# A change to a kernel

A Trainium2 kernel in raw Bass. Each change is traced through the code before it is run; then its result is given, and at the end why.

## The inputs

The reference program's inputs, by name, type and shape:

~~~text
x: float32 [2, 1024, 256]
ctx_1024: float32 [2, 77, 256]
mask_BxS2_bf1: bool [2, 77]
mask_Bx1x1xS2_ik0: int32 [2, 1, 1, 77]
L0_attn_Wq: float32 [256, 256]
L0_attn_Wk: float32 [256, 256]
L0_attn_Wv: float32 [256, 256]
L0_attn_Wo: float32 [256, 256]
L0_attn_W_down_kv: float32 [256, 64]
L0_attn_W_up_k: float32 [64, 256]
L0_attn_W_up_v: float32 [64, 256]
L0_xattn_Wq: float32 [256, 256]
L0_xattn_bq: float32 [256]
L0_xattn_Wk: float32 [256, 256]
L0_xattn_bk: float32 [256]
L0_xattn_Wv: float32 [256, 256]
L0_xattn_bv: float32 [256]
L0_xattn_Wo: float32 [256, 256]
L0_xattn_bo: float32 [256]
L0_ffn_w1: float32 [1024, 256]
L0_ffn_b1: float32 [1024]
L0_ffn_w2: float32 [256, 1024]
L0_ffn_b2: float32 [256]
L1_attn_Wq: float32 [256, 256]
L1_attn_bq: float32 [256]
L1_attn_Wk: float32 [256, 256]
L1_attn_bk: float32 [256]
L1_attn_Wv: float32 [256, 256]
L1_attn_bv: float32 [256]
L1_attn_Wo: float32 [256, 256]
L1_attn_bo: float32 [256]
L1_attn_random_matrix: float32 [16, 64]
L1_xattn_Wq: float32 [256, 256]
L1_xattn_bq: float32 [256]
L1_xattn_Wk: float32 [256, 256]
L1_xattn_bk: float32 [256]
L1_xattn_Wv: float32 [256, 256]
L1_xattn_bv: float32 [256]
L1_xattn_Wo: float32 [256, 256]
L1_xattn_bo: float32 [256]
L1_ffn_Wg: float32 [256, 8]
L1_ffn_bg: float32 [8]
L1_ffn_W1: float32 [8, 256, 1024]
L1_ffn_b1: float32 [8, 1024]
L1_ffn_W2: float32 [8, 1024, 256]
L1_ffn_b2: float32 [8, 256]
~~~

## The kernel

This version passes the check below. Parts that the changes do not touch are left out, as marked.

~~~python
from contextlib import ExitStack
import numpy as np
import concourse.bass as bass
from concourse import mybir
F32 = mybir.dt.float32
F32R = mybir.dt.float32r
BF16 = mybir.dt.bfloat16
U32 = mybir.dt.uint32
U8 = mybir.dt.uint8
I32 = mybir.dt.int32
ALU = mybir.AluOpType
ACT = mybir.ActivationFunctionType
AX = mybir.AxisListType.X
P = 128
B, S, D, H = 2, 1024, 256, 16
HD = D // H
T = B * S
KD = D // P
HP = P // HD
NT = T // P
TPG = 4
NG = NT // TPG
G = TPG * P
QT = S // P
C = 77
# ... lines 26 to 29 left out
E = 8
SLOT_TILES = 2 * NT + E - 1
# ... lines 32 to 36 left out
def wait(eng, sem, value):
    if isinstance(value, int) and value <= 0:
        return
    eng.wait_ge(sem, value)
class Steps:
    def __init__(self, eng, sem, start=0):
        self.eng, self.sem, self.n = eng, sem, start
# ... lines 44 to 46 left out
    def wait(self):
        self.eng.wait_ge(self.sem, self.n)
class Core:
    def __init__(self, nc):
        self.nc, self.block = nc, 0
        self.sems, self.zeroed = [], []
    def sb(self, ctx, name, shape, dt=F32):
        return ctx.enter_context(self.nc.sbuf_tensor(f"{name}_sb", list(shape), dt))
    def sem(self, name):
        self.sems.append(self.nc.alloc_semaphore(name=f"b{self.block}_{name}"))
        return self.sems[-1]
# ... lines 58 to 71 left out
        self.started = True
    def wait(self, eng):
        eng.wait_ge(self.done, 16 * len(self.copies))
def clear_slots(k, pool, zeros_set):
# ... lines 76 to 82 stand in the diff
    return w, [(w[n][:, :, :], d[n].rearrange("(k p) n -> p k n", p=P)) for n in names]
def load_tokens(k, d):
    nc = k.nc
    k.next_block()
    x_in, small_in = k.sem("x_in"), k.sem("small_in")
    with nc.Block() as block:
        @block.sync
        def _(sp):
            for g in range(NG):
                b, q = divmod(g * TPG, QT)
                sp.dma_start(k.x[:, g * TPG:(g + 1) * TPG, :],
                             d["x"][b, q * P:(q + TPG) * P, :].rearrange("(t p) n -> p t n", p=P)).then_inc(x_in, 16)
            sp.dma_start(k.ident[:, :], d["c_ident"]).then_inc(small_in, 16)
            sp.dma_start(k.hmask[:, :], d["c_hmask"]).then_inc(small_in, 16)
            sp.wait_ge(x_in, NG * 16)
            sp.wait_ge(small_in, 2 * 16)
def normalise(k, loads, keep=None):
# ... lines 100 to 102 left out
    xn_ready, turned, xt_done, loaded = k.sem("xn_ready"), k.sem("turned"), k.sem("xt_done"), k.sem("loaded")
    with ExitStack() as c, nc.Block() as block:
# ... lines 105 to 107 left out
        std = k.sb(c, f"std{sid}", [P, NT])
        std2 = k.sb(c, f"std2{sid}", [P, NT])
        rstd = k.sb(c, f"rstd{sid}", [P, NT])
# ... lines 111 to 117 stand in the diff
                sp.dma_start(dst, src).then_inc(loaded, 16)
            wait(sp, loaded, 16 * len(loads))
        @block.vector
        def _(dve):
# ... lines 122 to 129 left out
            dve.tensor_scalar(var[:, :], mv[:, :, 1], LN_EPS, None, ALU.add).then_inc(var_ready, 1)
# ... lines 131 to 141 left out
            for t in range(NT):
# ... lines 143 to 145 left out
                dve.tensor_scalar(xn(t), k.x[:, t, :], mv[:, t, 0:1], rstd[:, t:t + 1],
                                  ALU.subtract, ALU.mult).then_inc(xn_ready, 1)
        @block.scalar
        def _(act):
            act.wait_ge(var_ready, 1)
            act.activation(std[:, :], var[:, :], ACT.Sqrt).then_inc(std_ready, 1)
            for g in range(NG):
                act.wait_ge(turned, g + 1)
                for kd in range(KD):
                    act.activation(k.xt[:, kd, g * G:(g + 1) * G], k.ps[:, 2 * (g % 2) + kd, :],
                                   ACT.Copy).then_inc(xt_done, 1)
        @block.tensor
        def _(pe):
            for g in range(NG):
                wait(pe, xt_done, KD * (g - 1))
                for j in range(TPG):
                    pe.wait_ge(xn_ready, g * TPG + j + 1)
                    for kd in range(KD):
                        last = pe.transpose(k.ps[:, 2 * (g % 2) + kd, j * P:(j + 1) * P],
                                            xn(g * TPG + j)[:, kd * P:(kd + 1) * P], k.ident[:, :])
                last.then_inc(turned, 1)
def project_out(k, w, bias, attn):
# ... lines 168 to 171 left out
    out_ready, added = k.sem("out_ready"), k.sem("added")
    with ExitStack() as c, nc.Block() as block:
# ... lines 174 to 177 left out
        def _(sp):
            if bias is not None:
                sp.dma_start(bb[:, :], bias.partition_broadcast(P)).then_inc(bias_in, 16)
        @block.gpsimd
        def _(pool):
            if bias is not None:
                pool.wait_ge(bias_in, 16)
                for t in range(NT):
                    pool.tensor_tensor(k.x[:, t, :], k.x[:, t, :], bb[:, :], ALU.add).then_inc(biased, 1)
        @block.tensor
        def _(pe):
# ... lines 189 to 196 left out
            for g in range(NG):
                if g + 1 < NG:
                    turn(g + 1)
                for j in range(TPG):
# ... lines 201 to 203 left out
                    wait(pe, added, t - TPG + 1)
# ... lines 205 to 209 left out
        def _(act):
            for g in range(NG):
                act.wait_ge(turned, g + 1)
                wait(act, out_ready, (g - 1) * TPG)
                for kd in range(KD):
                    act.activation(at[:, kd, g % 2, :], k.ps[:, 2 * (g % 2) + kd, :], ACT.Copy).then_inc(at_done, 1)
        @block.vector
        def _(dve):
            for t in range(NT):
                if bias is not None:
                    dve.wait_ge(biased, t + 1)
                dve.wait_ge(out_ready, t + 1)
                dve.tensor_tensor(k.x[:, t, :], k.x[:, t, :], k.ps[:, 4 + t % TPG, 0:D], ALU.add).then_inc(added, 1)
                if t > 0:
                    dve.wait_ge(added, t)
                    dve.bn_stats(k.stats[:, t - 1, :], k.x[:, t - 1, :])
            dve.wait_ge(added, NT)
            dve.bn_stats(k.stats[:, NT - 1, :], k.x[:, NT - 1, :])
        k.stats_known = True
def latent_projections(k, v_heads, q_scratch, k_scratch):
# ... lines 230 to 237 left out
    stored = [k.sem(f"stored{s}") for s in range(4)]
    scale = 1.0 / 16.0
    NP = NG * 2 * KD
    with ExitStack() as c, nc.Block() as block:
# ... lines 242 to 251 left out
        def _(pe):
# ... lines 253 to 266 left out
            for g in range(NG):
                rows = slice(g * G, (g + 1) * G)
# ... lines 269 to 293 left out
        def _(dve):
            own = Steps(dve, bound_own)
            dve.tensor_tensor(wsum[:, :, :], k.w["wk_t"][:, :, :], k.w["wv_t"][:, :, :], ALU.add).then_inc(wsum_ready, 1)
            dve.wait_ge(wkv_ready, 1)
            dve.tensor_copy(wkv[:, :, :], k.ps[:, 7, 0:KD * L].rearrange("p (m n) -> p m n", m=KD)).then_inc(wkv_done, 1)
            for g in range(NG):
                for n in range(4 * g, 4 * g + 4):
# ... lines 301 to 304 left out
                    dve.scalar_tensor_tensor(out=rest[:, s, :], in0=k.ps[:, s, :], scalar=scale if s < 2 else 1.0,
                                             in1=parts[:, s, 0, :], op0=ALU.mult, op1=ALU.subtract).then_inc(rest1_done, 1)
# ... lines 307 to 329 left out
        def _(act):
            def copy_latent(g):
                act.wait_ge(lat_ready, g + 1)
                act.activation(lat[:, g * G:(g + 1) * G], k.ps[0:L, 4, :], ACT.Copy).then_inc(lat_done, 1)
            copy_latent(0)
            for g in range(NG):
                for n in range(4 * g, 4 * g + 4):
                    s = n % 4
                    act.wait_ge(qk_ready, n + 1)
                    wait(act, stored[s], 16 * g)
# ... lines 340 to 354 left out
        def _(sp):
            for n in range(NP):
                g, s = divmod(n, 4)
                b, half = divmod(g, 2)
                m = s % 2
                scratch = q_scratch if s < 2 else k_scratch
                sp.wait_ge(part3_done, n + 1)
                sp.dma_start(scratch[:, b * D + m * P:b * D + (m + 1) * P, half * G:(half + 1) * G]
                             .rearrange("c p n -> p c n"), parts[:, s, :, :]).then_inc(stored[s], 16)
            for s in range(4):
                sp.wait_ge(stored[s], 16 * NG)
def latent_attention(k, v_heads, attn, decay, q_scratch, k_scratch):
# ... lines 367 to 376 left out
    zeroed, zeros_set = k.sem("zeroed"), k.sem("zeros_set")
    BODY = B
    NB = H
# ... lines 380 to 384 left out
    with ExitStack() as c, nc.Block() as block:
# ... lines 386 to 397 left out
        def bodies(eng, body):
            body(0, True, False)
            with eng.Fori(1, NB - 1) as i:
                body(i, False, False)
            body(NB - 1, False, True)
# ... lines 403 to 423 left out
        def _(sp):
            def body(i, first, last):
                for u in range(BODY):
                    wait(sp, scored, (i - 1) * TB + (u + 1) * QT if not first else 0)
# ... lines 428 to 443 left out
        def _(pool):
# ... lines 445 to 447 left out
            def body(i, first, last):
                for s in range(TB):
                    u, q = divmod(s, QT)
                    n = i * TB + s
                    if q == 0:
                        wait(pool, mixed, i * GB - GB + (u + 1) * (QT // TPG) if not first else 0)
# ... lines 454 to 457 left out
                    pool.tensor_tensor(shift[:, s % 8:s % 8 + 1], peak[:, s % 8:s % 8 + 1], minus[:, :],
                                       ALU.mult).then_inc(shifted, 1)
# ... lines 460 to 462 left out
        def _(pe):
# ... lines 464 to 482 left out
            def mix_part(i, gs, part):
                gn = i * GB + gs
                u = gs % GB // (QT // TPG)
                if part == 0:
                    for half in range(2):
                        pe.wait_ge(pt_done[half], (gn + 1) * TPG)
                    pe.wait_ge(v_staged, i * BODY + gs // (QT // TPG) + 1)
# ... lines 490 to 501 left out
            def step(i, s, due):
                if due(s - LAG):
                    turn(i, s - LAG)
                gs, part = divmod(s - TPG - LAG, TPG)
                if part < len(MIX_PARTS) and due(gs * TPG):
                    mix_part(i, gs, part)
                gs = s // TPG - 2
                if s % TPG == 2 and due(gs * TPG):
                    turn_mix(i, gs)
                if s < TB and not (i is NB or (i is NB - 1 and s >= TB - 2)):
                    scores(i, s + 2)
# ... lines 513 to 516 left out
        def _(dve):
            def weight(i, gs):
# ... lines 519 to 525 left out
                dve.tensor_tensor(
                    attn[:, u * QT + half * TPG:u * QT + (half + 1) * TPG, bass.ds((i + gs // GB) * HD, HD)],
                    k.ps[:, 7, 0:P].rearrange("p (t d) -> p t d", d=32)[:, :, 0:HD],
                    inv[:, gs % 2, :].unsqueeze(2).to_broadcast([P, TPG, HD]), ALU.mult).then_inc(weighted, 1)
# ... lines 530 to 556 left out
            def step(i, s, due):
                if i is not NB:
                    dve.wait_ge(scored, i * TB + s + 1)
                    fade(i, s, k.ps[:, 2 * (s % 2):2 * (s % 2) + 2, :].rearrange("p a n -> p (a n)"))
                trailing(i, s, due)
# ... lines 562 to 567 left out
        def _(act):
            def copy_mix(i, gs):
                gn = i * GB + gs
                act.wait_ge(mixed, gn + 1)
                wait(act, mix_turned, gn - 1)
                act.activation(mix[:, gs % 2, :], k.ps[:, 6, 0:P], ACT.Copy).then_inc(mix_copied, 1)
            def step(i, s, due):
                if due(s - LAG):
                    copy_half(act, i, s - LAG, 0)
                    if s % 2 == 0:
                        copy_half(act, i, s - LAG, 1)
                if i is not NB:
                    n = i * TB + s
                    act.wait_ge(shifted, n + 1)
                    wait(act, inverted, i * GB + s // TPG - 3)
                    act.activation(pr[:, s % 4, :], pr[:, s % 4, :], ACT.Exp, bias=shift[:, s % 8:s % 8 + 1],
                                   accum_out=sums[:, (s // TPG) % 4, s % 4:s % 4 + 1]).then_inc(exp_done, 1)
                gs = s // TPG - 2
                if s % TPG == 1 and due(gs * TPG):
                    copy_mix(i, gs)
            steps(act, step)
def cross_attention(k, attn, wq, wk, wv, bq, bk, bv, mask, fill, ctx_t, later):
    nc = k.nc
    k.next_block()
    loaded, own_sem = k.sem("loaded"), k.sem("own")
# ... lines 593 to 602 left out
    with ExitStack() as c, nc.Block() as block:
# ... lines 604 to 610 left out
        keep = k.sb(c, f"keep{sid}", [P, B * C])
# ... lines 612 to 624 left out
        def _(sp):
            sp.dma_start(ctx_sb[:, :, :], ctx_t.rearrange("(k p) n -> p k n", p=P)).then_inc(loaded, 16)
            sp.dma_start(bq_sb[:, :], bq).then_inc(loaded, 16)
            sp.dma_start(bk_sb[:, :], bk).then_inc(loaded, 16)
            sp.dma_start(bv_sb[:, :], bv.partition_broadcast(C)).then_inc(loaded, 16)
            sp.dma_start(mask_sb[:, :], mask.partition_broadcast(P)).then_inc(loaded, 16)
            sp.dma_start(fill_sb[:, :], fill).then_inc(loaded, 16)
            later.start(sp)
        @block.tensor
        def _(pe):
            pe.wait_ge(loaded, 6 * 16)
# ... lines 636 to 653 left out
            pe.wait_ge(q_done, KD * NG)
# ... lines 655 to 699 left out
        def _(dve):
            own = Steps(dve, own_sem)
            dve.wait_ge(loaded, 6 * 16)
# ... lines 703 to 716 left out
            for m in range(KD):
                own.did(dve.tensor_tensor(kt[:, m, :], kt[:, m, :], keep[:, :], ALU.mult))
            own.wait()
            for b in range(B):
                own.did(dve.tensor_tensor(va[:, b, :, 0:HD], k.ps[0:C, 6 + b, 0:D].rearrange("p (h d) -> p h d", d=HD),
                                          bv_sb[:, :].rearrange("p (h d) -> p h d", d=HD), ALU.add))
                for m in range(KD):
                    for h in range(HP):
                        last = dve.tensor_scalar(kbd[:, b, m, h, :], kt[:, m, b * C:(b + 1) * C],
                                                 k.hmask[:, h:h + 1], None, ALU.mult)
# ... lines 727 to 730 left out
            def weight(t):
                dve.wait_ge(mix_turned, t + 1)
# ... lines 733 to 739 stand in the diff
                dve.wait_ge(scored[half], t + 1)
                s = k.ps[:, half * HALF:(half + 1) * HALF, 0:HB * C].rearrange("p a (h n) -> p a h n", n=C)
# ... lines 742 to 744 left out
                dve.tensor_tensor(pr[:, t % 3, heads, :].rearrange("p (a h) n -> p a h n", h=HB), s,
                                  peak[:, t % 2, heads].rearrange("p (a h) -> p a h", h=HB).unsqueeze(3)
                                  .to_broadcast([P, HALF, HB, C]), ALU.subtract).then_inc(shifted[half], 1)
            for t in range(NT + 3):
# ... lines 749 to 751 left out
                if t >= 3:
                    weight(t - 3)
        @block.scalar
        def _(act):
# ... lines 756 to 770 left out
            act.wait_ge(loaded, 6 * 16)
# ... lines 772 to 795 left out
        def _(sp):
            raws.start(sp)
        @block.tensor
        def _(pe):
            pe.wait_ge(summed, 3)
            pe.matmul(k.ps[:, 0, 0:2], ones[:, :], part[:, :], start=True, stop=True).then_inc(totalled, 1)
        @block.scalar
        def _(act):
            raws.wait(act)
            for i in range(2):
                act.activation(tmp[i][:, :], raws.tiles[i][:, :], ACT.Abs, accum_out=part[:, i:i + 1]).then_inc(summed, 1)
        @block.vector
        def _(dve):
            own = Steps(dve, own_sem)
            dve.memset(ones[:, :], 1.0).then_inc(summed, 1)
            raws.wait(dve)
            dve.wait_ge(totalled, 1)
            own.did(dve.tensor_scalar(mean[:, :], k.ps[:, 0, 0:2], 1.0 / (F * D), 1e-5, ALU.mult, ALU.max))
            own.wait()
            own.did(dve.reciprocal(wsc[:, :], mean[:, :]))
            own.wait()
            own.did(dve.reciprocal(winvs[:, :], wsc[:, :]))
            for i in range(2):
                own.did(dve.tensor_scalar(tmp[i][:, :], raws.tiles[i][:, :], wsc[:, i:i + 1], ROUND, ALU.mult, ALU.add))
                own.wait()
                own.did(dve.tensor_scalar(raws.tiles[i][:, :], tmp[i][:, :], -ROUND, -1.0, ALU.add, ALU.max))
                own.wait()
                own.did(dve.tensor_scalar(quants[i], raws.tiles[i][:, :], 1.0, None, ALU.min))
            own.wait()
def ternary_ffn(k, w1q, w2q, winv, b1, b2):
    nc = k.nc
    k.next_block()
    loaded, biased = k.sem("loaded"), k.sem("biased")
# ... lines 829 to 834 left out
    hq_ready, h_turned, hqt_done, down_ready, added = (
        k.sem("hq_ready"), k.sem("h_turned"), k.sem("hqt_done"), k.sem("down_ready"), k.sem("added"))
    NF = F // 512
    normalised, x_squared = k.sem("normalised"), k.sem("x_squared")
    with ExitStack() as c, nc.Block() as block:
# ... lines 840 to 858 left out
        def _(sp):
            sp.dma_start(b1b[:, :], b1.partition_broadcast(P)).then_inc(loaded, 16)
            sp.dma_start(b2b[:, :], b2.partition_broadcast(P)).then_inc(loaded, 16)
# ... lines 862 to 887 left out
        def _(dve):
# ... lines 889 to 897 left out
            dve.tensor_scalar(var, mv[:, :, 1], LN_EPS, None, ALU.add).then_inc(var_ready, 1)
            dve.wait_ge(std_ready, 1)
            root(own, rstd, ss, var, scl, t1, std)
            for t in range(NT):
                dve.tensor_scalar(y[:, t, :], k.x[:, t, :], mv[:, t, 0:1], rstd[:, t:t + 1],
                                  ALU.subtract, ALU.mult).then_inc(normalised, 1)
# ... lines 904 to 908 left out
            dve.tensor_scalar(var, ss, 1.0 / D, LN_EPS, ALU.mult, ALU.add).then_inc(squared, 1)
# ... lines 910 to 912 left out
            def quantise_x(t):
# ... lines 914 to 917 left out
                dve.tensor_scalar(xq[:, t % 2, :], xr[:, t % 2, :], ROUND, -ROUND, ALU.add, ALU.add).then_inc(xq_ready, 1)
            quantise_x(0)
            quantise_x(1)
            dve.wait_ge(loaded, 32)
            for t in range(NT):
                dve.wait_ge(up_ready, t + 1)
                wait(dve, gelu_done, t - 1)
                dve.scalar_tensor_tensor(out=pre[:, t % 2, :], in0=k.ps[:, 2 + 2 * (t % 2):4 + 2 * (t % 2), :].rearrange("p a n -> p (a n)"),
                                         scalar=xinv[:, t:t + 1], in1=b1b[:, :], op0=ALU.mult, op1=ALU.add).then_inc(pre_ready, 1)
# ... lines 927 to 935 left out
            dve.tensor_scalar(var, ss2, 1.0 / F, LN_EPS, ALU.mult, ALU.add).then_inc(squared, 1)
# ... lines 937 to 939 left out
            def quantise_h(t):
# ... lines 941 to 944 left out
                dve.tensor_scalar(hq[:, t % 2, :], pre[:, t % 2, :], ROUND, -ROUND, ALU.add, ALU.add).then_inc(hq_ready, 1)
# ... lines 946 to 950 left out
            for t in range(NT):
# ... lines 952 to 954 left out
                dve.scalar_tensor_tensor(out=k.x[:, t, :], in0=k.ps[:, 6 + t % 2, 0:D], scalar=xinv[:, t:t + 1],
                                         in1=k.x[:, t, :], op0=ALU.mult, op1=ALU.add).then_inc(added, 1)
# ... lines 957 to 988 left out
        def _(pe):
# ... lines 990 to 1015 left out
            for t in range(NT):
                pe.wait_ge(hqt_done, t + 1)
                wait(pe, added, t - 1)
# ... lines 1019 to 1025 left out
def feature_attention(k, attn, wq, wk, wv, bq, bk, bv, random_matrix):
    nc = k.nc
    k.next_block()
    loaded, own_sem, operands_done = k.sem("loaded"), k.sem("own"), k.sem("operands_done")
# ... lines 1030 to 1040 left out
    with ExitStack() as c, nc.Block() as block:
# ... lines 1042 to 1055 left out
        def _(sp):
            sp.dma_start(bq_sb[:, :], bq).then_inc(loaded, 16)
            sp.dma_start(bk_sb[:, :], bk).then_inc(loaded, 16)
            sp.dma_start(bv_sb[:, :], bv.partition_broadcast(P)).then_inc(loaded, 16)
            for h in range(HP):
                sp.dma_start(r8[h * HD:(h + 1) * HD, :], random_matrix).then_inc(loaded, 16)
        @block.tensor
        def _(pe):
# ... lines 1064 to 1081 left out
            pe.wait_ge(loaded, 16 * (3 + HP))
# ... lines 1083 to 1120 left out
            for g in range(NG):
                pe.wait_ge(proj_done, KD * (NG + g + 1))
# ... lines 1123 to 1139 left out
        def _(act):
            def copy_proj(n):
# ... lines 1142 to 1145 left out
                elif g >= NG:
                    act.wait_ge(x_ready, KP - KD * TPG if g == NG else (KP if g == NG + 1 else KP + PAIRS * (g - NG - 1)))
                bias = bk_sb if g < NG else bq_sb
                act.activation(pj[:, g % 2, m, :], k.ps[:, 4 + m, :], ACT.Identity, bias=bias[:, m:m + 1]).then_inc(proj_done, 1)
            act.wait_ge(loaded, 16 * (3 + HP))
# ... lines 1151 to 1159 left out
        def _(dve):
# ... lines 1161 to 1163 left out
            dve.wait_ge(loaded, 16 * (3 + HP))
# ... lines 1165 to 1174 left out
            def feature(n):
# ... lines 1176 to 1184 left out
                dve.scalar_tensor_tensor(out=dst, in0=k.ps[:, n % 4, :], scalar=0.0, in1=low[:, n % 4, :],
                                         op0=ALU.max, op1=ALU.add).then_inc(feat_done, 1)
            def copy_v(t):
                dve.wait_ge(v_ready, t + 1)
                dve.tensor_tensor(va[:, t, :, 0:HD], k.ps[:, 6, 0:D].rearrange("p (h d) -> p h d", d=HD),
                                  bv_sb[:, :].rearrange("p (h d) -> p h d", d=HD), ALU.add).then_inc(v_done, 1)
# ... lines 1191 to 1196 left out
            def weight(t):
                dve.wait_ge(mixed, t + 1)
                o = k.ps[:, 6 + t % 2, 0:H * V1].rearrange("p (h d) -> p h d", d=V1)
                dve.tensor_scalar(den[:, t % 2, :], o[:, :, HD], FLOOR, None, ALU.max).then_inc(floored, 1)
# ... lines 1201 to 1207 stand in the diff
            for n in range(1, KP + QP + 1):
                if n < KP + QP:
                    if n < KP and n % KD == 0:
# ... lines 1211 to 1218 left out
                g, p = divmod(done - KP - 1, PAIRS)
                if done - KP - 1 >= PAIRS and p % 2 == 1 and p // 2 < TPG and g <= NG - 1:
                    weight((g - 1) * TPG + p // 2)
            for j in range(TPG):
                weight((NG - 1) * TPG + j)
def route(k, r, xn, scratch, wg, bg, b1, w2, b2):
    nc = k.nc
    k.next_block()
    loaded, weights_in, own_sem, gated, cw_done = (
        k.sem("loaded"), k.sem("weights_in"), k.sem("own"), k.sem("gated"), k.sem("cw_done"))
    exp_ready, exp_done, turned, turned_done = k.sem("exp_ready"), k.sem("exp_done"), k.sem("turned"), k.sem("turned_done")
# ... lines 1230 to 1236 stand in the diff
        bg_sb = k.sb(c, "bg", [P, E])
# ... lines 1238 to 1243 stand in the diff
        m1 = k.sb(c, "gate_max", [P, NT])
        ssum = k.sb(c, "gate_sum", [P, NT])
        inv = k.sb(c, "gate_inv", [P, NT])
        best = k.sb(c, "best", [P, NT, 8])
        best_at = k.sb(c, "best_at", [P, NT, 8], U32)
# ... lines 1249 to 1257 left out
        first = k.sb(c, "first_tile", [P, E])
        place = k.sb(c, "place", [P, NT, E])
        place_r = k.sb(c, "place_r", [P, 2, NT])
        owned = k.sb(c, "owned", [1, SLOT_TILES, E])
        owner = k.sb(c, "owner", [1, SLOT_TILES])
# ... lines 1263 to 1265 left out
        def wide(a):
            return a.unsqueeze(2).to_broadcast([P, NT, E])
        @block.sync
        def _(sp):
            sp.dma_start(wg_sb[:, :, :], wg.rearrange("(k p) n -> p k n", p=P)).then_inc(loaded, 16)
            sp.dma_start(bg_sb[:, :], bg.partition_broadcast(P)).then_inc(loaded, 16)
# ... lines 1272 to 1277 stand in the diff
            sp.wait_ge(b1_split, 1)
            sp.dma_start(scratch.b1.rearrange("c e n -> e c n"), b1_pieces[:, :, :]).then_inc(b1_out, 16)
            sp.wait_ge(b1_out, 16)
            sp.wait_ge(weights_in, E * 16)
            r.w1_in.wait(sp)
        @block.gpsimd
        def _(pool):
            pool.memset(ones[:, :], 1.0).then_inc(ones_set, 1)
            if not k.slots_cleared:
                clear_slots(k, pool, zeros_set)
            pool.wait_ge(k.slots_zeroed, 16)
# ... lines 1289 to 1300 stand in the diff
                                     start=kd == 0, stop=kd == KD - 1)
            last.then_inc(gated, 1)
# ... lines 1303 to 1308 left out
            for g in range(NG):
# ... lines 1310 to 1317 left out
        def _(act):
            act.dma_start(b1_rows[:, :], b1).then_inc(b1_in, 16)
            act.wait_ge(exp_ready, 1)
            act.activation(prob[:, :, :].rearrange("p t e -> p (t e)"), logit[:, :, :].rearrange("p t e -> p (t e)"),
                           ACT.Exp).then_inc(exp_done, 1)
            for g in range(NG):
                act.wait_ge(turned, g + 1)
                act.activation(cwt[:, g * TPG:(g + 1) * TPG, :].rearrange("p t n -> p (t n)"), k.ps[0:E, 1 + g, :],
                               ACT.Copy).then_inc(turned_done, 1)
        @block.vector
        def _(dve):
            own = Steps(dve, own_sem)
            def step(ins):
                own.did(ins)
                own.wait()
            dve.wait_ge(b1_in, 16)
            for n in range(3):
                ins = dve.tensor_copy(b1_pieces[:, n, :], b1_rows[:, :])
                if n == 2:
                    ins.then_inc(b1_split, 1)
# ... lines 1338 to 1344 stand in the diff
            step(dve.tensor_reduce(m1[:, :], logit[:, :, :], AX, ALU.max))
            dve.tensor_tensor(logit[:, :, :], logit[:, :, :], wide(m1[:, :]), ALU.subtract).then_inc(exp_ready, 1)
            dve.wait_ge(exp_done, 1)
            step(dve.tensor_reduce(ssum[:, :], prob[:, :, :], AX, ALU.add))
            step(dve.reciprocal(inv[:, :], ssum[:, :]))
            step(dve.tensor_tensor(prob[:, :, :], prob[:, :, :], wide(inv[:, :]), ALU.mult))
# ... lines 1351 to 1357 left out
            for n in range(2):
                own.did(dve.tensor_tensor(hot[:, n, :, :], iota[:, 0:E].unsqueeze(1).to_broadcast([P, NT, E]),
                                          wide(at[:, :, n]), ALU.is_equal))
            own.wait()
            dve.tensor_tensor(both[:, :, :], hot[:, 0, :, :], hot[:, 1, :, :], ALU.add).then_inc(hot_done, 1)
# ... lines 1363 to 1377 left out
            step(dve.tensor_tensor(place[:, :, :], place[:, :, :], tiles[:, :].unsqueeze(1).to_broadcast([P, NT, E]), ALU.add))
            for n in range(2):
                step(dve.tensor_tensor(weighed[:, :, :], hot[:, n, :, :], place[:, :, :], ALU.mult))
                step(dve.tensor_reduce(place_r[:, n, :], weighed[:, :, :], AX, ALU.add))
            dve.tensor_copy(r.slot[:, :, :], place_r[:, :, :]).then_inc(placed, 1)
            step(dve.tensor_tensor(owned[:, :, :], iota[0:1, 0:SLOT_TILES].unsqueeze(2).to_broadcast([1, SLOT_TILES, E]),
                                   first[0:1, :].unsqueeze(1).to_broadcast([1, SLOT_TILES, E]), ALU.is_ge))
            step(dve.tensor_reduce(owner[:, :], owned[:, :, :], AX, ALU.add))
            step(dve.tensor_scalar(owner[:, :], owner[:, :], -1.0, None, ALU.add))
            own.did(dve.tensor_copy(r.owner[:, :], owner[:, :]))
            step(dve.tensor_tensor(ssum[:, :], best[:, :, 0], best[:, :, 1], ALU.add))
            step(dve.tensor_scalar(ssum[:, :], ssum[:, :], 1e-8, None, ALU.add))
            step(dve.reciprocal(inv[:, :], ssum[:, :]))
            for n in range(2):
# ... lines 1392 to 1397 stand in the diff
def experts(k, r, scratch):
    nc = k.nc
    k.next_block()
    x_in = [k.sem(f"x_in{u}") for u in range(2)]
# ... lines 1402 to 1415 stand in the diff
        h = k.xt[:, 0, :].rearrange("p (u n) -> p u n", u=2)
        ht = k.xt[:, 1, :].rearrange("p (u f n) -> p u f n", u=2, f=FT)
        def bodies(eng, step):
            for s in range(BODY):
                step(0, s)
            with eng.Fori(1, NB - 1) as i:
                for s in range(BODY):
                    step(i, s)
            for s in range(BODY):
                step(NB - 1, s)
            step(NB, 0)
        def exists(i, s):
            return not isinstance(i, int) or i * BODY + s < SLOT_TILES
        @block.sync
        def _(sp):
# ... lines 1431 to 1437 stand in the diff
        def _(pe):
            def turn_x(i, s):
                n = i * BODY + s
                u = s % 2
                pe.wait_ge(x_in[u], (i + s // BODY + 1) * 16)
                wait(pe, x_copied, n)
                for kd in range(KD):
                    last = pe.transpose(k.ps[:, 7, (u * KD + kd) * P:(u * KD + kd + 1) * P],
                                        xs[:, u, kd * P:(kd + 1) * P], k.ident[:, :])
                last.then_inc(x_turned, 1)
            def up(i, s, half):
                n = i * BODY + s
# ... lines 1450 to 1471 left out
            def down(i, s):
                n = i * BODY + s
                pe.wait_ge(ht_done, n + 1)
                wait(pe, y_copied, n)
# ... lines 1476 to 1480 left out
                last.then_inc(y_ready, 1)
            def step(i, s):
                if exists(i, s + 1):
                    up(i, s + 1, 0)
                turn_h(i, s)
                if exists(i, s + 1):
                    up(i, s + 1, 1)
                if exists(i, s + 2):
                    turn_x(i, s + 2)
                down(i, s)
            pe.wait_ge(ones_set, 1)
            pe.wait_ge(b1_in, 16)
# ... lines 1493 to 1495 left out
            up(0, 0, 1)
            bodies(pe, step)
# ... lines 1498 to 1503 stand in the diff
                n = i * BODY + s
                u = s % 2
                act.wait_ge(x_turned, n + 1)
                wait(act, pre_ready, n - 1)
                act.activation(xst[:, u, :, :].rearrange("p k n -> p (k n)"), k.ps[:, 7, u * D:(u + 1) * D],
                               ACT.Copy).then_inc(x_copied, 1)
            def hidden(i, s):
                n = i * BODY + s
                act.wait_ge(pre_ready, n + 1)
# ... lines 1513 to 1578 stand in the diff
       "L1_attn_random_matrix", "L1_xattn_bq", "L1_xattn_bk", "L1_xattn_bv", "L1_xattn_bo",
       "L1_ffn_Wg", "L1_ffn_bg", "L1_ffn_W1", "L1_ffn_b1", "L1_ffn_W2", "L1_ffn_b2"]
TURNED = {"wk_t": "L0_attn_Wk", "wv_t": "L0_attn_Wv", "x0q": "L0_xattn_Wq", "x0k": "L0_xattn_Wk", "x0v": "L0_xattn_Wv",
# ... lines 1582 to 1586 left out
    pass
def program(nc, d, out, upto=99):
    with ExitStack() as ctx:
# ... lines 1590 to 1604 stand in the diff
                q_scratch = nc.dram_tensor("q_parts", (3, B * D, S), BF16).ap()
                k_scratch = nc.dram_tensor("k_parts", (3, B * D, S), BF16).ap()
                k.w, loads = square_weights(k, c, d, ["L0_attn_Wq", "L0_attn_Wo", "wk_t", "wv_t"])
# ... lines 1608 to 1615 left out
                v_heads = k.sb(c, "v_heads", [P, B * H, QT, HD])
# ... lines 1617 to 1646 left out
        with ExitStack() as c:
# ... lines 1648 to 1651 left out
            if upto >= 5:
                with ExitStack() as c2:
                    w, loads = square_weights(k, c2, d, ["x1q", "x1k", "x1v", "x1o"])
                    normalise(k, loads)
                    cross_attention(k, attn, w["x1q"], w["x1k"], w["x1v"], d["L1_xattn_bq"], d["L1_xattn_bk"],
                                    d["L1_xattn_bv"], d["c_mask1"], d["c_fill1"], d["c_ctx_t"], r.w1_in)
                    project_out(k, w["x1o"], d["L1_xattn_bo"], attn)
            if upto >= 6:
                r.w2 = k.sb(c, "experts_w2", [P, E, FT, D])
                r.slot = k.sb(c, "slot", [P, 2, NT], U32)
                r.weight = k.sb(c, "choice_weight", [P, 2, NT])
# ... lines 1663 to 1669 stand in the diff
                experts(k, r, scratch)
                combine(k, r, scratch, out)
        if upto < 6:
            k.next_block()
            stored = k.sem("stored")
            with nc.Block() as block:
                @block.sync
                def _(sp):
                    sp.dma_start(out.rearrange("b (t p) n -> p (b t) n", p=P), k.x[:, :, :]).then_inc(stored, 16)
                    sp.wait_ge(stored, 16)
COLUMNS = ["L0_xattn_bq", "L0_xattn_bk", "L1_attn_bq", "L1_attn_bk", "L1_xattn_bq", "L1_xattn_bk"]
def split3(v):
    rows = []
    for _ in range(3):
# ... lines 1684 to 1688 left out
    return np.repeat(np.array(rows, np.float32)[:, None], P, axis=1)
def layout(inputs):
    a = {n: np.ascontiguousarray(inputs[n]) for n in INS}
    for n, src in TURNED.items():
        a[n] = np.ascontiguousarray(np.swapaxes(np.asarray(inputs[src]), -1, -2))
    for n in COLUMNS:
        b = np.asarray(inputs[n])
        a[n] = np.ascontiguousarray(np.swapaxes(b.reshape(b.shape[:-1] + (-1, P)), -1, -2))
    a["c_ctx_t"] = np.ascontiguousarray(np.asarray(inputs["ctx_1024"]).reshape(B * C, D).T)
    a["c_mask0"] = np.ascontiguousarray(inputs["mask_BxS2_bf1"]).view(np.uint8).reshape(B * C)
    a["c_mask1"] = np.ascontiguousarray(inputs["mask_Bx1x1xS2_ik0"]).reshape(B * C)
    a["c_fill0"], a["c_fill1"] = split3(-1e8), split3(-1e9)
# ... lines 1701 to 1706 stand in the diff
    return a
def kernel(**inputs):
    import concourse.bacc as bacc
# ... lines 1710 to 1712 left out
    d = {n: nc.dram_tensor(f"in_{n}", a.shape, mybir.dt.from_np(a.dtype), kind="ExternalInput").ap()
         for n, a in arrays.items()}
    out = nc.dram_tensor("out_0", (B, S, D), F32, kind="ExternalOutput").ap()
# ... lines 1716 to 1718 left out
~~~

## The check

Each version is built for the chip and then run in the instruction-level simulator with its race detector on. The run must end, and the outputs must be finite and agree with the reference within bounds. A version can fail by a data race, a semaphore race, a deadlock, NaN or inf, wrong values, a read of memory that it has not written, or a refusal by the build. The simulator fills memory that was never written with NaN and refuses most reads of bytes that still belong to an earlier tile. The race detector takes semaphore waits and drains, with what follows from them, as order. Queue order serves between TensorE's matmuls and transposes, except in the row-tile case below; on another engine it does not order a compute instruction's write after an earlier compute instruction's read, whatever the distance. It also counts as data races, when nothing orders them, two engines on one PSUM bank and 32-partition quadrant, reads included; two matmuls from different row tiles of one tiling mode into one bank and quadrant; and two Pool instructions in which different Q7 cores both read or both write the same 16 partitions, the cores being counted from each operand's start partition. A wait on an engine's compute instruction covers its earlier compute instructions. Most reads of SBUF or PSUM bytes last written under another tensor's name are refused, padding included.

## Change 1, to the kernel above

~~~diff
--- before.py
+++ after.py
@@ -76,7 +76,7 @@
     pool.memset(k.zeros[:, :], 0.0).then_inc(zeros_set, 1)
     pool.wait_ge(zeros_set, 1)
     pool.dma_start(k.slots_x.rearrange("(t p) n -> p t n", p=P),
-                   k.zeros[:, :].unsqueeze(1).to_broadcast([P, SLOT_TILES, D])).then_inc(k.slots_zeroed, 16)
+                   k.zeros[:, :].unsqueeze(1).to_broadcast([P, SLOT_TILES, D + 1])).then_inc(k.slots_zeroed, 16)
     k.slots_cleared = True
 def square_weights(k, ctx, d, names):
     w = {n: k.sb(ctx, n, [P, KD, D]) for n in names}
@@ -111,7 +111,7 @@
         if keep is None:
             ring = k.sb(c, f"xn{sid}", [P, 2 * TPG, D])
         def xn(t):
-            return ring[:, t % (2 * TPG), :] if keep is None else keep[:, t, :]
+            return ring[:, t % (2 * TPG), :] if keep is None else keep[:, t, 0:D]
         @block.sync
         def _(sp):
             for dst, src in loads:
@@ -733,7 +733,7 @@
                 o = k.ps[:, 7, :].rearrange("p (h d) -> p h d", d=VW)
                 dve.reciprocal(inv[:, t % 2, :], o[:, :, HD]).then_inc(inverted, 1)
                 dve.wait_ge(inverted, t + 1)
-                dve.tensor_tensor(attn[:, t, :].rearrange("p (h d) -> p h d", d=HD), o[:, :, 0:HD],
+                dve.tensor_tensor(attn[:, t, 0:D].rearrange("p (h d) -> p h d", d=HD), o[:, :, 0:HD],
                                   inv[:, t % 2, :].unsqueeze(2).to_broadcast([P, H, HD]), ALU.mult).then_inc(weighted, 1)
             def shift(t, half):
                 heads = slice(half * HALF * HB, (half + 1) * HALF * HB)
@@ -1201,7 +1201,7 @@
                 dve.wait_ge(floored, t + 1)
                 dve.reciprocal(inv[:, t % 2, :], den[:, t % 2, :]).then_inc(inverted, 1)
                 dve.wait_ge(inverted, t + 1)
-                dve.tensor_tensor(attn[:, t, :].rearrange("p (h d) -> p h d", d=HD), o[:, :, 0:HD],
+                dve.tensor_tensor(attn[:, t, 0:D].rearrange("p (h d) -> p h d", d=HD), o[:, :, 0:HD],
                                   inv[:, t % 2, :].unsqueeze(2).to_broadcast([P, H, HD]), ALU.mult).then_inc(weighted, 1)
             copy_v(0)
             lower(0)
@@ -1230,7 +1230,7 @@
     b2_ready, b2_added = k.sem("b2_ready"), k.sem("b2_added")
     hot_done, ones_set, counted, placed, scattered = (
         k.sem("hot_done"), k.sem("ones_set"), k.sem("counted"), k.sem("placed"), k.sem("scattered"))
-    zeros_set = k.sem("zeros_set")
+    zeros_set, numbered = k.sem("zeros_set"), k.sem("numbered")
     b1_in, b1_split, b1_out = k.sem("b1_in"), k.sem("b1_split"), k.sem("b1_out")
     with ExitStack() as c, nc.Block() as block:
         wg_sb = k.sb(c, "wg", [P, KD, E])
@@ -1238,6 +1238,7 @@
         b2_sb = k.sb(c, "b2", [E, D])
         iota = k.sb(c, "iota", [P, IOTA])
         before = k.sb(c, "before", [P, P])
+        numbers = k.sb(c, "numbers", [P, NT])
         ones = k.sb(c, "ones", [P, P])
         logit = k.sb(c, "logit", [P, NT, E])
         prob = k.sb(c, "prob", [P, NT, E])
@@ -1272,6 +1273,7 @@
             sp.dma_start(b2_sb[:, :], b2).then_inc(loaded, 16)
             sp.dma_start(iota[:, :], k.iota_in).then_inc(loaded, 16)
             sp.dma_start(before[:, :], k.before_in).then_inc(loaded, 16)
+            sp.dma_start(numbers[:, :], k.numbers_in).then_inc(loaded, 16)
             r.w1_in.start(sp)
             for e in range(E):
                 sp.dma_start(r.w2[:, e, :, :], w2[e].rearrange("(k p) n -> p k n", p=P)).then_inc(weights_in, 16)
@@ -1289,12 +1291,14 @@
             pool.wait_ge(placed, 1)
             for n in range(2 * NT):
                 choice, t = divmod(n, NT)
+                if t == 0:
+                    pool.wait_ge(numbered, choice + 1)
                 pool.indirect_dma_start(out=scratch.x[:, :], out_offset=bass.IndirectOffsetOnAxis(ap=r.slot[:, choice, t:t + 1], axis=0),
                                         in_=xn[:, t, :], in_offset=None).then_inc(scattered, 16)
             pool.wait_ge(scattered, 2 * NT * 16)
         @block.tensor
         def _(pe):
-            pe.wait_ge(loaded, 80)
+            pe.wait_ge(loaded, 96)
             for t in range(NT):
                 for kd in range(KD):
                     last = pe.matmul(k.ps[:, 0, t * E:(t + 1) * E], k.xt[:, kd, t * P:(t + 1) * P], wg_sb[:, kd, :],
@@ -1338,7 +1342,8 @@
                 else:
                     step(ins)
                     step(dve.tensor_tensor(b1_rows[:, :], b1_rows[:, :], b1_pieces[:, n, :], ALU.subtract))
-            dve.wait_ge(loaded, 80)
+            dve.wait_ge(loaded, 96)
+            dve.tensor_copy(xn[:, :, D], numbers[:, :]).then_inc(numbered, 1)
             dve.wait_ge(gated, 1)
             step(dve.tensor_tensor(logit[:, :, :], k.ps[:, 0, 0:NT * E].rearrange("p (t e) -> p t e", e=E),
                                    bg_sb[:, :].unsqueeze(1).to_broadcast([P, NT, E]), ALU.add))
@@ -1392,6 +1397,8 @@
                 step(dve.tensor_tensor(r.weight[:, n, :], best[:, :, n], inv[:, :], ALU.mult))
                 step(dve.tensor_tensor(hot[:, n, :, :], hot[:, n, :, :], wide(r.weight[:, n, :]), ALU.mult))
             dve.tensor_tensor(cw[:, :, :], hot[:, 0, :, :], hot[:, 1, :, :], ALU.add).then_inc(cw_done, 1)
+            dve.wait_ge(scattered, NT * 16)
+            dve.tensor_scalar(xn[:, :, D], numbers[:, :], float(T), None, ALU.add).then_inc(numbered, 1)
             for t in range(NT):
                 dve.wait_ge(b2_ready, t + 1)
                 dve.tensor_tensor(k.x[:, t, :], k.x[:, t, :], k.ps[:, 5 + t % 2, 0:D], ALU.add).then_inc(b2_added, 1)
@@ -1402,14 +1409,16 @@
     y_out = [k.sem(f"y_out{u}") for u in range(2)]
     ones_set, x_turned, x_copied = k.sem("ones_set"), k.sem("x_turned"), k.sem("x_copied")
     pre_ready, h_done, h_turned, ht_done = k.sem("pre_ready"), k.sem("h_done"), k.sem("h_turned"), k.sem("ht_done")
-    y_ready, y_copied = k.sem("y_ready"), k.sem("y_copied")
+    y_ready, y_copied, to_taken = k.sem("y_ready"), k.sem("y_copied"), k.sem("to_taken")
     BODY = 2
     NB = (SLOT_TILES - 1) // BODY
     HALF = F // 2
-    b1_in = k.sem("b1_in")
+    b1_in, idle_in = k.sem("b1_in"), k.sem("idle_in")
     with ExitStack() as c, nc.Block() as block:
         b1 = k.sb(c, "hidden_bias", [3, E * F], BF16)
-        xs = k.sb(c, "slots_x", [P, 2, D])
+        xs = k.sb(c, "slots_x", [P, 2, D + 1])
+        to = k.sb(c, "output_row", [P, 2], U32)
+        idle = k.sb(c, "idle_rows", [P, SLOT_TILES])
         xst = k.sb(c, "slots_xt", [P, 2, KD, P])
         ys = k.sb(c, "slots_y", [P, 2, D])
         ones = k.sb(c, "one_rows", [3, P], BF16)
@@ -1431,7 +1440,9 @@
             def step(i, s):
                 n = i * BODY + s
                 wait(sp, x_turned, n - 1)
+                wait(sp, to_taken, n - 1)
                 sp.dma_start(xs[:, s, :], scratch.x[bass.ds(n * P, P), :]).then_inc(x_in[s], 16)
+            sp.dma_start(idle[:, :], k.idle_in).then_inc(idle_in, 16)
             sp.dma_start(b1[:, :], scratch.b1.rearrange("c e n -> c (e n)")).then_inc(b1_in, 16)
             bodies(sp, step)
         @block.tensor
@@ -1498,6 +1509,14 @@
         @block.gpsimd
         def _(pool):
             pool.memset(ones[:, :], 1.0).then_inc(ones_set, 1)
+            def step(i, s):
+                n = i * BODY + s
+                pool.wait_ge(to_taken, n + 1)
+                pool.wait_ge(y_copied, n + 1)
+                pool.nop(nofuse=True)
+                pool.indirect_dma_start(out=scratch.y[:, :], out_offset=bass.IndirectOffsetOnAxis(ap=to[:, s:s + 1], axis=0),
+                                        in_=ys[:, s, :], in_offset=None).then_inc(y_out[s], 16)
+            bodies(pool, step)
         @block.scalar
         def _(act):
             def copy_x(i, s):
@@ -1513,66 +1532,73 @@
                 wait(act, h_turned, n - 1)
                 act.activation(h[:, s, :], k.ps[:, 2 * s:2 * s + 2, :].rearrange("p a n -> p (a n)"),
                                ACT.Gelu_apprx_tanh).then_inc(h_done, 1)
-            def store(i, s):
-                act.wait_ge(y_copied, i * BODY + s + 1)
-                act.dma_start(scratch.y[bass.ds((i * BODY + s) * P, P), :], ys[:, s % 2, :]).then_inc(y_out[s % 2], 16)
             def step(i, s):
                 hidden(i, s)
                 if exists(i, s + 2):
                     copy_x(i, s + 2)
-                if not (isinstance(i, int) and i * BODY + s == 0):
-                    store(i, s - 1)
             copy_x(0, 0)
             copy_x(0, 1)
             bodies(act, step)
-            store(NB, 0)
         @block.vector
         def _(dve):
+            def take_rows(i, s):
+                u, later = s % 2, s // BODY
+                dve.wait_ge(x_in[u], (i + later + 1) * 16)
+                if not (isinstance(i, int) and i + later == 0):
+                    dve.wait_ge(y_out[u], (i + later) * 16)
+                dve.tensor_tensor(to[:, u:u + 1], xs[:, u, D:D + 1], idle[:, bass.ds(i * BODY + s, 1)], ALU.max).then_inc(to_taken, 1)
             def step(i, s):
                 n = i * BODY + s
                 dve.wait_ge(h_turned, n + 1)
                 wait(dve, y_ready, n - 1)
                 dve.tensor_copy(ht[:, s, :, :].rearrange("p f n -> p (f n)"),
                                 k.ps[:, 4:6, :].rearrange("p a n -> p (a n)")).then_inc(ht_done, 1)
+                if exists(i, s + 1):
+                    take_rows(i, s + 1)
                 dve.wait_ge(y_ready, n + 1)
                 if not (isinstance(i, int) and i == 0):
                     dve.wait_ge(y_out[s], i * 16)
                 dve.tensor_copy(ys[:, s, :], k.ps[:, 6, s * D:(s + 1) * D]).then_inc(y_copied, 1)
+            dve.wait_ge(idle_in, 16)
+            take_rows(0, 0)
             bodies(dve, step)
             for s in range(BODY):
                 dve.wait_ge(y_out[s], (NB + (s == 0)) * 16)
 def combine(k, r, scratch, out):
     nc = k.nc
     k.next_block()
-    LANES = 8
-    gathered = [k.sem(f"gathered{u}") for u in range(LANES)]
+    y_in = [k.sem(f"y_in{u}") for u in range(TPG)]
     added, stored = k.sem("added"), k.sem("stored")
     with ExitStack() as c, nc.Block() as block:
-        rows = k.xt[:, :, :].rearrange("p k n -> p (k n)").rearrange("p (u n) -> p u n", n=D)
-        @block.gpsimd
-        def _(pool):
-            for n in range(2 * NT):
-                t, choice = divmod(n, 2)
-                wait(pool, added, n - LANES + 1)
-                pool.indirect_dma_start(out=rows[:, n % LANES, :], out_offset=None, in_=scratch.y[:, :],
-                                        in_offset=bass.IndirectOffsetOnAxis(ap=r.slot[:, choice, t:t + 1], axis=0)
-                                        ).then_inc(gathered[n % LANES], 16)
+        rows = k.xt[:, :, :].rearrange("p k n -> p (k n)").rearrange("p (u t n) -> p u t n", u=TPG, n=D)
+        @block.sync
+        def _(sp):
+            def fetch(n):
+                g, choice = divmod(n, 2)
+                wait(sp, added, (n - TPG + 1) * TPG)
+                first = SLOT_TILES * P + choice * T + g * G
+                sp.dma_start(rows[:, n % TPG, :, :], scratch.y[first:first + G, :].rearrange("(t p) n -> p t n", p=P)
+                             ).then_inc(y_in[n % TPG], 16)
+            for n in range(2 * NG):
+                fetch(n)
         @block.vector
         def _(dve):
-            for n in range(2 * NT):
-                t, choice = divmod(n, 2)
-                dve.wait_ge(gathered[n % LANES], 16 * (n // LANES + 1))
-                wait(dve, added, n)
-                dve.scalar_tensor_tensor(out=k.x[:, t, :], in0=rows[:, n % LANES, :], scalar=r.weight[:, choice, t:t + 1],
-                                         in1=k.x[:, t, :], op0=ALU.mult, op1=ALU.add).then_inc(added, 1)
-        @block.sync
-        def _(sp):
+            for n in range(2 * NG):
+                g, choice = divmod(n, 2)
+                dve.wait_ge(y_in[n % TPG], 16 * (n // TPG + 1))
+                wait(dve, added, n * TPG)
+                for j in range(TPG):
+                    t = g * TPG + j
+                    dve.scalar_tensor_tensor(out=k.x[:, t, :], in0=rows[:, n % TPG, j, :], scalar=r.weight[:, choice, t:t + 1],
+                                             in1=k.x[:, t, :], op0=ALU.mult, op1=ALU.add).then_inc(added, 1)
+        @block.scalar
+        def _(act):
             for g in range(NG):
-                sp.wait_ge(added, 2 * TPG * (g + 1))
+                act.wait_ge(added, 2 * TPG * (g + 1))
                 b, q = divmod(g * TPG, QT)
-                sp.dma_start(out[b, q * P:(q + TPG) * P, :].rearrange("(t p) n -> p t n", p=P),
-                             k.x[:, g * TPG:(g + 1) * TPG, :]).then_inc(stored, 16)
-            sp.wait_ge(stored, NG * 16)
+                act.dma_start(out[b, q * P:(q + TPG) * P, :].rearrange("(t p) n -> p t n", p=P),
+                              k.x[:, g * TPG:(g + 1) * TPG, :]).then_inc(stored, 16)
+            act.wait_ge(stored, NG * 16)
 INS = ["x", "L0_attn_W_down_kv", "L0_attn_W_up_k", "L0_attn_W_up_v", "L0_attn_Wq", "L0_attn_Wo",
        "L0_xattn_bq", "L0_xattn_bk", "L0_xattn_bv", "L0_xattn_bo", "L0_ffn_b1", "L0_ffn_b2",
        "L1_attn_Wq", "L1_attn_bq", "L1_attn_Wk", "L1_attn_bk", "L1_attn_Wv", "L1_attn_bv", "L1_attn_Wo", "L1_attn_bo",
@@ -1590,15 +1616,15 @@
         k = Core(nc)
         k.x = k.sb(ctx, "x", [P, NT, D])
         k.xt = k.sb(ctx, "xt", [P, KD, T])
-        attn = k.sb(ctx, "attn", [P, NT, D])
+        attn = k.sb(ctx, "attn", [P, NT, D + 1])
         k.ident = k.sb(ctx, "ident", [P, P])
         k.hmask = k.sb(ctx, "hmask", [P, HP])
-        k.iota_in, k.before_in = d["c_iota"], d["c_before"]
+        k.iota_in, k.before_in, k.numbers_in, k.idle_in = d["c_iota"], d["c_before"], d["c_numbers"], d["c_idle"]
         k.ps = ctx.enter_context(nc.psum_tensor("banks", [P, 8, 512], F32))
         k.stats, k.stats_known = k.sb(ctx, "stats", [P, NT, 6]), False
-        k.zeros = k.sb(ctx, "zeros", [P, D])
+        k.zeros = k.sb(ctx, "zeros", [P, D + 1])
         k.slots_zeroed, k.slots_cleared = nc.alloc_semaphore(name="slots_zeroed"), False
-        k.slots_x = nc.dram_tensor("slots_x", (SLOT_TILES * P, D), F32).ap()
+        k.slots_x = nc.dram_tensor("slots_x", (SLOT_TILES * P, D + 1), F32).ap()
         load_tokens(k, d)
         with ExitStack() as c:
             if upto >= 1:
@@ -1663,7 +1689,7 @@
                 r.owner = k.sb(c, "tile_owner", [1, SLOT_TILES], I32)
                 scratch = Slots()
                 scratch.x = k.slots_x
-                scratch.y = nc.dram_tensor("slots_y", (SLOT_TILES * P, D), F32).ap()
+                scratch.y = nc.dram_tensor("outputs_y", (2 * T + SLOT_TILES * P, D), F32).ap()
                 scratch.b1 = nc.dram_tensor("b1_parts", (3, E, F), BF16).ap()
                 normalise(k, [], keep=attn)
                 route(k, r, attn, scratch, d["L1_ffn_Wg"], d["L1_ffn_bg"], d["L1_ffn_b1"], d["L1_ffn_W2"], d["L1_ffn_b2"])
@@ -1701,6 +1727,8 @@
     a["c_ident"] = np.eye(P, dtype=np.float32)
     a["c_hmask"] = (np.arange(P)[:, None] // HD == np.arange(HP)[None, :]).astype(np.float32)
     a["c_iota"] = np.repeat(np.arange(IOTA, dtype=np.float32)[None, :], P, axis=0)
+    a["c_idle"] = np.ascontiguousarray(np.arange(SLOT_TILES * P, dtype=np.float32).reshape(SLOT_TILES, P).T)
+    a["c_numbers"] = np.ascontiguousarray((SLOT_TILES * P + np.arange(T, dtype=np.float32)).reshape(NT, P).T)
     a["c_before"] = np.triu(np.ones((P, P), np.float32), 1)
     width = (2 * QT - 1) * P
     a["c_decay"] = np.exp(-DECAY * np.abs(np.arange(P)[:, None] + (QT - 1) * P - np.arange(width)[None, :])).astype(np.float32)
~~~

### Trace

1. Hunks in order.
 - clear_slots: broadcast width D+1 = 257.
 - normalise: `keep[:, t, 0:D]`.
 - cross_attention and feature_attention: `attn[:, t, 0:D]`.
 - route: semaphore `numbered`, tile `numbers` [128,16], a sixth `loaded` DMA, waits 80 to 96, column D of `xn` written twice, Pool gated on `numbered`.
 - experts: `to_taken`, `idle_in`, `xs` widened, `to` (U32 [128,2]), `idle` [128,39], Pool scatter replaces the ACT `store`, DVE `take_rows`.
 - combine: SP fetches groups into `k.xt`, DVE adds, ACT stores.
 - program and layout: `attn`, `zeros`, `slots_x` widened; `outputs_y` has 2T+39*128 rows; constants `c_idle`, `c_numbers`.

2. Clearing. SLOT_TILES = 2*16+7 = 39. `pool.memset(k.zeros[:, :], 0.0)` covers all 257 columns, and `slots_x` is (4992, 257), so source and destination shapes agree. Column D of every slot starts as 0.0. Closed by that memset and `zeros_set`.

3. `attn` is now [128,16,257], rows of 1028 B. The printed writers before route select `0:D` or a `bass.ds(.., HD)` range below 256. Could a reader flatten "t n"? project_out's reads of `attn` are in lines left out, so that stays unseen. The printed reader in route, `in_=xn[:, t, :]`, wants 257 columns, matching `scratch.x[:, :]`.

4. `loaded` in route. The former constant 80 is five DMAs; one more gives 96, and both printed waits, PE and DVE, say 96. `numbers` is therefore landed before `dve.tensor_copy(xn[:, :, D], numbers[:, :])`. That copy writes [128,16] with stride 257 floats, fp32 in SBUF, legal on VectorE. normalise has ended its block, so nobody else is touching column D.

5. Scatter ordering. Pool at n=0 waits `numbered` 1; n=0..15 send choice 0. At n=16 it waits `numbered` 2. DVE runs to cw, then `dve.wait_ge(scattered, NT * 16)` = 256. Could choice-1 scatters fill that count early? They cannot be issued before `numbered` is 2, which comes after this wait, so 256 means all sixteen scatters have landed. The second column write therefore follows every earlier read of it, and follows the first write through the same chain. DVE has signalled `placed` long before this wait, so Pool is not held by it. PE's b2 work needs only cw_done and b2_added, while the printed Pool code needs neither. No cycle is found.

6. Numbers. `c_numbers[p,t]` = 4992+128t+p; with `float(T)` choice 1 adds 2048. The maximum is 4992+4095 = 9087, exact in fp32, inside 9088 rows. `c_idle[p,s]` = 128s+p, at most 4991. ALU.max picks the token number wherever a token was scattered (at least 4992) and the idle row where column D is 0. The Trainium skill's DMA page requires unique destination indices in one scatter: token-choice pairs are distinct, idle rows are distinct, and the two ranges are disjoint. The U32 output of an fp32 operation has the same form of conversion as `r.slot` from `place_r`; the values are integers, so rounding does not enter.

7. experts loop counts. NB = 19; bodies gives tiles 0,1, then i=1..17, then 36,37, then 38: 39 tiles. `take_rows(0, 0)` plus one call in each step with `exists(i, s + 1)`: 38 more, 39 in all. At i=18, s=1 the call is take_rows(18,2): u=0, later=1, column 38, x_in[0] >= 20*16. Tile 38 is the twentieth even tile, so that count agrees. At (19,0), exists(19,1) asks 39<39, false.

8. Reuse of `xs`. SP for tile n waits x_turned n-1 and to_taken n-1, so tile n-2 has been both transposed and read by DVE. n=0 and 1 skip through `value <= 0`. Since the next load of a slot waits on both readers, the x_in[u] count at either reader is met only by its own load. Each parity has its own semaphore, as the DMA page wants for in-flight slots.

9. Reuse of `to` and `ys`. take_rows for tile n waits y_out[u] >= 16*(i+later), every earlier scatter of that parity. For tile 2: i=0, s=2, later=1, wait 16, the scatter of tile 0. A scatter of tile n itself needs to_taken n+1, so the count cannot run ahead. Pool waits to_taken n+1 and y_copied n+1 before its DMA, so offsets and data are written; `ys` is rewritten only after `dve.wait_ge(y_out[s], i * 16)`. The Pool `nop` is a sequencer instruction after those waits; it carries no signal and its position harms nothing.

10. Deadlock question: DVE in step n sits in take_rows(n+1) before y_copied n+1. It needs x_in for n+1 and the scatter of n-1. That scatter needs y_copied n and to_taken n, both made in earlier DVE steps. The load of n+1 needs x_turned n (tile n-1) and to_taken n. PE turns tile n+1 inside step n-1, before down(n-1); that needs to_taken n, made in DVE step n-2 after ht_done n-1, which rests on turn_h(n-2) from PE's previous step. The sequence moves forward: for n=1, take_rows(0,2) waits on tile 0's scatter, which has to_taken 1 and y_copied 1. No cycle.

11. Removed ACT store. Its y_copied wait goes with it. ACT's remaining writes are `xst`, guarded by pre_ready n-1, and `h`, guarded by h_turned n-1; its bank 7 read waits x_turned, and turn_x waits x_copied n. The waits in up are left out; none of the printed accesses needed y_copied through ACT. Final DVE waits are y_out[0] >= 20*16 and y_out[1] >= 19*16, matching 20 and 19 scatters, so DRAM rows are landed before combine.

12. combine. `k.xt` holds 4096 floats = 4*4*256. fetch(n) waits added >= (n-3)*4: n=4 waits 4 (group 0 consumed), n=7 waits 16. First rows: n=0 4992..5503, n=1 7040.., n=7 4992+2048+1536 = 8576..9087. Row (t p) matches the number 128t+p. Every token has both choices scattered, so no row read is unwritten. DVE waits added n*4 before group n, which orders choice 1's read of k.x after choice 0's write. y_in[u] reaches 16 then 32, the second only after the first was consumed. ACT waits 8(g+1), after both choices of the group, and later DVE writes touch other tiles.

13. Space and operands. Growth is 64 B for attn, 64 for numbers, 4 for zeros, about 172 in experts: small. `idle[:, bass.ds(..., 1)]` is a dynamic free-axis slice in SBUF, and both DVE inputs start at partition 0, so the two-quadrant hang rule is not met.

14. Weighing. No fault was found. The riskiest new access is DVE's rewrite of `to` while a scatter may still read it, closed by `dve.wait_ge(y_out[u], (i + later) * 16)`; next is the second write of column D, closed by `dve.wait_ge(scattered, NT * 16)`. The residue is unseen readers of `attn`. The forecast is a pass.

Verdict before the run: it passes the check (chance of passing: 85 in 100).

### Result

The version passed the check.

## Why change 1 passed

A near version was refused by the build:

~~~text
ValueError: Your last dimension for slots_x ap.ap=[[257, 128], [32896, 39]] isn't contiguous! This results in O(n) DMAs for 1 element each. Fix or silence with `dma_start(..., allow_slow_non_contiguous=True)` or `with nc.allow_non_contiguous_dma(reason=...)`, which add [1, 1] padding
  line 1643, in program: latent_attention(k, v_heads, attn, k.decay, q_scratch, k_scratch)
  line 444, in latent_attention: @block.gpsimd
  line 462, in _: clear_slots(k, pool, zeros_set)
  line 80, in clear_slots: pool.dma_start(slots[:, :, D:D + 1], k.idle_rows).then_inc(k.slots_zeroed, 16)
~~~

From that version to this one (the hunks that bear on the fault; 3 others are left out):

~~~diff
--- before.py
+++ after.py
@@ -76,7 +76,6 @@
     pool.memset(k.zeros[:, :], 0.0).then_inc(zeros_set, 1)
     pool.wait_ge(zeros_set, 1)
-    slots = k.slots_x.rearrange("(t p) n -> p t n", p=P)
-    pool.dma_start(slots[:, :, 0:D], k.zeros[:, :].unsqueeze(1).to_broadcast([P, SLOT_TILES, D])).then_inc(k.slots_zeroed, 16)
-    pool.dma_start(slots[:, :, D:D + 1], k.idle_rows).then_inc(k.slots_zeroed, 16)
+    pool.dma_start(k.slots_x.rearrange("(t p) n -> p t n", p=P),
+                   k.zeros[:, :].unsqueeze(1).to_broadcast([P, SLOT_TILES, D + 1])).then_inc(k.slots_zeroed, 16)
     k.slots_cleared = True
 def square_weights(k, ctx, d, names):
@@ -1289,5 +1288,5 @@
             if not k.slots_cleared:
                 clear_slots(k, pool, zeros_set)
-            pool.wait_ge(k.slots_zeroed, 32)
+            pool.wait_ge(k.slots_zeroed, 16)
             pool.wait_ge(placed, 1)
             for n in range(2 * NT):
@@ -1546,5 +1547,5 @@
                 if not (isinstance(i, int) and i + later == 0):
                     dve.wait_ge(y_out[u], (i + later) * 16)
-                dve.tensor_copy(to[:, u:u + 1], xs[:, u, D:D + 1]).then_inc(to_taken, 1)
+                dve.tensor_tensor(to[:, u:u + 1], xs[:, u, D:D + 1], idle[:, bass.ds(i * BODY + s, 1)], ALU.max).then_inc(to_taken, 1)
             def step(i, s):
                 n = i * BODY + s
@@ -1575,5 +1577,5 @@
                 g, choice = divmod(n, 2)
                 wait(sp, added, (n - TPG + 1) * TPG)
-                first = choice * T + g * G
+                first = SLOT_TILES * P + choice * T + g * G
                 sp.dma_start(rows[:, n % TPG, :, :], scratch.y[first:first + G, :].rearrange("(t p) n -> p t n", p=P)
                              ).then_inc(y_in[n % TPG], 16)
@@ -1618,8 +1620,8 @@
         k.ident = k.sb(ctx, "ident", [P, P])
         k.hmask = k.sb(ctx, "hmask", [P, HP])
-        k.iota_in, k.before_in, k.numbers_in, k.idle_rows = d["c_iota"], d["c_before"], d["c_numbers"], d["c_idle_rows"]
+        k.iota_in, k.before_in, k.numbers_in, k.idle_in = d["c_iota"], d["c_before"], d["c_numbers"], d["c_idle"]
         k.ps = ctx.enter_context(nc.psum_tensor("banks", [P, 8, 512], F32))
         k.stats, k.stats_known = k.sb(ctx, "stats", [P, NT, 6]), False
-        k.zeros = k.sb(ctx, "zeros", [P, D])
+        k.zeros = k.sb(ctx, "zeros", [P, D + 1])
         k.slots_zeroed, k.slots_cleared = nc.alloc_semaphore(name="slots_zeroed"), False
         k.slots_x = nc.dram_tensor("slots_x", (SLOT_TILES * P, D + 1), F32).ap()
@@ -1726,6 +1728,6 @@
     a["c_hmask"] = (np.arange(P)[:, None] // HD == np.arange(HP)[None, :]).astype(np.float32)
     a["c_iota"] = np.repeat(np.arange(IOTA, dtype=np.float32)[None, :], P, axis=0)
-    a["c_numbers"] = np.ascontiguousarray(np.arange(T, dtype=np.float32).reshape(NT, P).T)
-    a["c_idle_rows"] = np.ascontiguousarray((2 * T + np.arange(SLOT_TILES * P, dtype=np.float32)).reshape(SLOT_TILES, P).T[:, :, None])
+    a["c_idle"] = np.ascontiguousarray(np.arange(SLOT_TILES * P, dtype=np.float32).reshape(SLOT_TILES, P).T)
+    a["c_numbers"] = np.ascontiguousarray((SLOT_TILES * P + np.arange(T, dtype=np.float32)).reshape(NT, P).T)
     a["c_before"] = np.triu(np.ones((P, P), np.float32), 1)
     width = (2 * QT - 1) * P
~~~

The change needs a 257th column in every slot row, holding the output row of each occupied slot; the near version kept the idle slots' rows there too. Initialising that column is where the near version broke.

The near version wrote it by itself, with `pool.dma_start(slots[:, :, D:D + 1], k.idle_rows)`. The message shows the destination as `[[257, 128], [32896, 39]]`: 128*39 = 4992 separate elements, one in each row of 257 floats; the last dimension steps 32896 floats, and the builder refuses it as not contiguous. The message gives the rule. The Trainium skill's DMA page gives the cost behind it, one descriptor per element.

The passing version writes whole rows from `k.zeros[:, :].unsqueeze(1).to_broadcast([P, SLOT_TILES, D + 1])`, so each destination run is 257 contiguous floats. The single-column writes that remain, such as `dve.tensor_copy(xn[:, :, D], numbers[:, :])`, are Vector instructions, not DMAs.

Since the column now starts at 0.0, idle numbers come from the SBUF tile `idle` through `ALU.max`. That works because idle rows are 0 to 4991 and token rows start at 4992 = 39*128; the combine offset `SLOT_TILES * P` follows the same order. With one clearing DMA, `pool.wait_ge(k.slots_zeroed, 16)` counts all of it.

On a chip. No chip run of this version is shown, and a pass in the simulator leaves that open.

The trace in hindsight. The forecast was right. Steps 5 to 12 decided it, closing column reuse, row numbering, slot reuse, the step order and the final counts. Step 2 checked that the clearing shapes agree but did not ask whether the DMA's last dimension is contiguous, which is where the near version was refused; step 14 ranked the rewrite of `to` as riskiest instead. Step 5's "needs only cw_done and b2_added" cannot be confirmed: those PE lines are left out, and ACT's printed `turned_done` may also stand in that path. Step 10 leans on the left-out body of `turn_h`. The result settles for the check the doubt about unseen readers of the widened `attn` in step 3.

To carry over. When a change adds a per-row field to a DRAM buffer, check that each DMA filling it has a contiguous last dimension; if a maximum then merges a zero-filled field with defaults, check that every real value exceeds every default.
